# A change to a kernel

A Trainium2 kernel in Tile for eight cores. Each change is traced through the code before it is run; then its result is given, and at the end why.

## The inputs

From the reference program:

~~~python
kernel_name = 'mk_adj_preln_d2_adj_r2_ec9bae'
~~~

The reference program's inputs, by name, type and shape, before any split over the cores:

~~~text
x: bfloat16 [32, 256, 512]
adj: bfloat16 [32, 256, 256]
L0_gnn_router_w: bfloat16 [512, 4]
L0_gnn_router_b: bfloat16 [4]
L0_gnn_expert_w: bfloat16 [4, 512, 512]
L0_gnn_bn_gamma: bfloat16 [4, 512]
L0_gnn_bn_beta: bfloat16 [4, 512]
L1_gnn_Wq: bfloat16 [512, 512]
L1_gnn_Wk: bfloat16 [512, 512]
L1_gnn_Wv: bfloat16 [512, 512]
L1_gnn_Wo: bfloat16 [512, 512]
~~~

## The kernel

This version passes the check below. Lines that stand in the diff are not repeated here, as marked.

~~~python
from concourse import mybir, bass
from concourse.masks import make_identity
from concourse.libnrt import (PhysicalAddress, get_dma_mask_from_physical,
                              logical_to_physical_core_id)
dt = mybir.dt
# ... lines 6 to 11 stand in the diff
SCALE = 512.0 ** -0.5
SHIFT = 10.0
# ... lines 14 to 19 stand in the diff
    out = outs[0]
# ... lines 21 to 41 stand in the diff
        G.dma_start(out=rb[:], in_=ins["L0_gnn_router_b"][:].unsqueeze(0).to_broadcast([128, 4]))
# ... lines 43 to 65 stand in the diff
        V.memset(shift[:], -SHIFT)
        desc = sb.tile([128, 4], f32, name="desc")
        for e in range(4):
            V.memset(desc[:, e:e + 1], float(4 - e))
# ... lines 70 to 260 stand in the diff
                    p = psM("qk_ps")
                    for d in range(2):
# ... lines 263 to 411 stand in the diff
~~~

## The check

Each version is built for the chip and then run in the instruction-level simulator with its race detector on. The run must end, and the outputs must be finite and agree with the reference within bounds. A version can fail by a data race, a semaphore race, a deadlock, NaN or inf, wrong values, a read of memory that it has not written, or a refusal by the build. The simulator fills memory that was never written with NaN and refuses most reads of bytes that still belong to an earlier tile. Tile gives a tile its slot at its first write; tiles of one tag take their slots in the order in which the code first writes them, while other ready work may be reordered; a deadlock over slots is found when the kernel is built. The race detector takes semaphore waits and drains, with what follows from them, as order. Queue order serves between TensorE's matmuls and transposes, except in the row-tile case below; on another engine it does not order a compute instruction's write after an earlier compute instruction's read, whatever the distance. It also counts as data races, when nothing orders them, two engines on one PSUM bank and 32-partition quadrant, reads included; two matmuls from different row tiles of one tiling mode into one bank and quadrant; and two Pool instructions in which different Q7 cores both read or both write the same 16 partitions, the cores being counted from each operand's start partition. A wait on an engine's compute instruction covers its earlier compute instructions. Most reads of SBUF or PSUM bytes last written under another tensor's name are refused, padding included.

## Change 1, to the kernel above

~~~diff
--- before.py
+++ after.py
@@ -6,6 +6,7 @@
 AF = mybir.ActivationFunctionType
 ALU = mybir.AluOpType
 AX = mybir.AxisListType
+ET = mybir.EngineType
 bf, f32, i32 = dt.bfloat16, dt.float32, dt.int32
 GROUPS = [list(range(8))]
 B = 4
@@ -14,6 +15,9 @@
 def input_shard_spec():
     s = ("core_a", "core_b", "hbm")
     return {"x": (s, None, None), "adj": (s, None, None)}
+def pull(gen, n):
+    for _ in range(n):
+        next(gen, None)
 def kernel(tc, ins, outs):
     nc = tc.nc
     x, adj = ins["x"], ins["adj"]
@@ -21,21 +25,28 @@
     V, S, G, T = nc.vector, nc.scalar, nc.gpsimd, nc.tensor
     with tc.sbuf_pool(name="sb", bufs=1) as sb, tc.sbuf_pool(name="wk", bufs=2) as wk, \
             tc.psum_pool(name="ps", bufs=2) as ps:
-        def psS():
-            return ps.tile([128, 2, 512], f32, name="psS", tag="S", bufs=2)
+        def psS(name="psS"):
+            return ps.tile([128, 2, 512], f32, name=name, tag="S", bufs=2)
         def psM(name="psM"):
             return ps.tile([128, 512], f32, name=name, tag="M", bufs=2)
         def psO():
             return ps.tile([128, 2, 4, 33], f32, name="psO", tag="O", bufs=2)
         S.preload_act_table_set("natural_log_exp_and_others")
-        xn = [sb.tile([128, 2, 512], bf, name=f"xn{b}", tag=f"xn{b}") for b in range(B)]
+        xn = [sb.tile([128, 2, 512], bf, name=f"xn{b}") for b in range(B)]
         adjT = [sb.tile([128, 2, 256], bf, name=f"adjT{b}") for b in range(B)]
         W = sb.tile([128, 4 * 4 * 512], bf, name="W")
-        xT = [sb.tile([128, 4, 256], bf, name=f"xT{b}") for b in range(B)]
+        wn_all = sb.tile([128, 4 * 4 * 512], bf, name="wn_all")
         for b in range(B):
             nc.sync.dma_start(out=xn[b][:], in_=x[b].rearrange("(t p) d -> p t d", p=128))
-        for b in range(B):
-            nc.sync.dma_start_transpose(out=adjT[b][:], in_=adj[b])
+            nc.scalar.dma_start_transpose(out=adjT[b][:], in_=adj[b])
+        for e in range(4):
+            nc.sync.dma_start(out=W[:, e * 2048:(e + 1) * 2048].rearrange("p (k d) -> p k d", k=4),
+                              in_=ins["L0_gnn_expert_w"][e].rearrange("(k p) d -> p k d", p=128))
+        wT, wn = {}, {}
+        for i, n in enumerate(("Wq", "Wk", "Wv", "Wo")):
+            wT[n] = sb.tile([128, 4, 512], bf, name=n)
+            wn[n] = wn_all[:, 2048 * i:2048 * i + 2048].rearrange("p (o i) -> p o i", o=4)
+            nc.sync.dma_start(out=wn[n], in_=ins["L1_gnn_" + n].rearrange("(o p) i -> p o i", p=128))
         rw = sb.tile([128, 4, 4], bf, name="rw")
         G.dma_start(out=rw[:], in_=ins["L0_gnn_router_w"][:, :].rearrange("(k p) e -> p k e", p=128))
         rb = sb.tile([128, 4], bf, name="rb")
@@ -43,23 +54,14 @@
         gb = sb.tile([32, 128], bf, name="gb")
         G.dma_start(out=gb[0:16, :], in_=ins["L0_gnn_bn_gamma"][:, :].rearrange("e (k p) -> (e k) p", p=128))
         G.dma_start(out=gb[16:32, :], in_=ins["L0_gnn_bn_beta"][:, :].rearrange("e (k p) -> (e k) p", p=128))
-        for e in range(4):
-            S.dma_start(out=W[:, e * 2048:(e + 1) * 2048].rearrange("p (k d) -> p k d", k=4),
-                        in_=ins["L0_gnn_expert_w"][e].rearrange("(k p) d -> p k d", p=128))
-        wT, wn = {}, {}
-        wn_all = sb.tile([128, 4 * 4 * 512], bf, name="wn_all")
-        for n in ("Wq", "Wk", "Wv", "Wo"):
-            wT[n] = sb.tile([128, 4, 512], bf, name=n)
-            wn[n] = wn_all[:, 2048 * len(wn):2048 * len(wn) + 2048].rearrange("p (o i) -> p o i", o=4)
-            nc.sync.dma_start(out=wn[n], in_=ins["L1_gnn_" + n].rearrange("(o p) i -> p o i", p=128))
         ident = sb.tile([128, 128], bf, name="ident")
         make_identity(nc, ident[:])
         ones_m = sb.tile([128, 128], bf, name="ones_m")
         V.memset(ones_m[:], 1.0 / 512.0)
         ones_f = sb.tile([128, 128], f32, name="ones_f")
         V.memset(ones_f[:], 1.0)
-        ones_c = sb.tile([128, 1], bf, name="ones_c")
-        V.memset(ones_c[:], 1.0)
+        one1 = sb.tile([1, 1], bf, name="one1")
+        V.memset(one1[:], 1.0)
         eps = sb.tile([128, 1], f32, name="eps")
         V.memset(eps[:], 1e-5)
         shift = sb.tile([128, 1], f32, name="shift")
@@ -70,191 +72,263 @@
         Vg = [sb.tile([128, 2, 16, 33], bf, name=f"Vg{b}") for b in range(B)]
         for b in range(B):
             G.memset(Vg[b][:, :, :, 32:33], 1.0)
+        rw2 = sb.tile([128, 4, 8], f32, name="rw2")
+        G.tensor_copy(rw2[:].rearrange("p e (k c) -> p e k c", c=2),
+                      rw[:].rearrange("p k e -> p e k").unsqueeze(3).to_broadcast([128, 4, 4, 2]))
         h = [sb.tile([128, 2, 512], bf, name=f"h{b}", tag=f"h{b}") for b in range(B)]
-        for b in range(B):
+        adjS = [sb.tile([128, 2, 256], bf, name=f"adjS{b}") for b in range(B)]
+        rhl = [sb.tile([128, 2, 2], bf, name=f"rhl{b}") for b in range(B)]
+        Gt = [sb.tile([128, 4, 256], bf, name=f"Gt{b}", tag=f"Gt{b}") for b in range(B)]
+        hs_ps = psM("hs_ps")
+        idx = [sb.tile([128, 2], i32, name=f"idx{q}") for q in range(2)]
+        oh = sb.tile([128, 4, 4], f32, name="oh")
+        def ln1(b):
             st = wk.tile([128, 2, 6], f32, name="st1")
             mv = wk.tile([128, 2, 2], f32, name="mv1")
             rs = wk.tile([128, 2], f32, name="rs1")
-            nb = wk.tile([128, 2], f32, name="nb1")
             for t in range(2):
                 V.bn_stats(st[:, t, :], xn[b][:, t, :])
                 V.bn_aggr(mv[:, t, :], st[:, t, :])
             S.activation(rs[:], mv[:, :, 1], AF.Ln, bias=eps[:])
             S.activation(rs[:], rs[:], AF.Exp, scale=-0.5)
-            V.scalar_tensor_tensor(nb[:], mv[:, :, 0], -1.0, rs[:], op0=ALU.mult, op1=ALU.mult)
             for t in range(2):
-                S.activation(h[b][:, t, :], xn[b][:, t, :], AF.Relu, scale=rs[:, t:t + 1], bias=nb[:, t:t + 1])
-        Gt = [sb.tile([128, 4, 256], bf, name=f"Gt{b}", tag=f"Gt{b}") for b in range(B)]
-        hs_ps = psM("hs_ps")
-        for b in range(B):
-            for k in range(4):
-                for m in range(2):
-                    T.matmul(hs_ps[:, b * 4 + k:b * 4 + k + 1], lhsT=h[b][:, m, k * 128:(k + 1) * 128],
-                             rhs=ones_c[:], start=(m == 0), stop=(m == 1))
-            g_ps = psS()
+                V.tensor_scalar(h[b][:, t, :], xn[b][:, t, :], mv[:, t, 0:1], 0.0, op0=ALU.subtract, op1=ALU.max)
+            for t in range(2):
+                G.tensor_scalar(adjS[b][:, t, :], adjT[b][:, t, :], rs[:, t:t + 1], None, op0=ALU.mult)
+            G.tensor_copy(rhl[b][:, :, 0], rs[:])
+            G.tensor_tensor(rhl[b][:, :, 1], rs[:], rhl[b][:, :, 0], ALU.subtract)
+        def gmat(b):
+            g_ps = psS("g_ps")
             for k in range(4):
                 for m in range(2):
                     T.matmul(g_ps[:, k // 2, (k % 2) * 256:(k % 2) * 256 + 256],
-                             lhsT=h[b][:, m, k * 128:(k + 1) * 128], rhs=adjT[b][:, m, :],
+                             lhsT=h[b][:, m, k * 128:(k + 1) * 128], rhs=adjS[b][:, m, :],
                              start=(m == 0), stop=(m == 1))
+            for k in range(4):
+                c = (b * 4 + k) * 2
+                for m in range(2):
+                    T.matmul(hs_ps[:, c:c + 2], lhsT=h[b][:, m, k * 128:(k + 1) * 128],
+                             rhs=rhl[b][:, m, :], start=(m == 0), stop=(m == 1))
             for j in range(2):
-                eng = V.tensor_copy if j == 0 else S.copy
-                eng(Gt[b][:, 2 * j:2 * j + 2, :].rearrange("p a n -> p (a n)"), g_ps[:, j, :])
-        hs = sb.tile([128, 4, 4], f32, name="hs")
-        V.tensor_copy(hs[:].rearrange("p b k -> p (b k)"), hs_ps[:, 0:16])
-        pr = sb.tile([128, 4, 4, 4], f32, name="pr")
-        V.tensor_tensor(pr[:], hs[:].unsqueeze(2).to_broadcast([128, 4, 4, 4]),
-                        rw[:].rearrange("p k e -> p e k").unsqueeze(1).to_broadcast([128, 4, 4, 4]), ALU.mult)
-        prs = sb.tile([128, 16], f32, name="prs")
-        V.tensor_reduce(prs[:].rearrange("p (b e) -> p b e", b=4), pr[:], axis=AX.X, op=ALU.add)
-        sc_ps = psM("sc_ps")
-        T.matmul(sc_ps[:, 0:16], lhsT=ones_f[:], rhs=prs[:], start=True, stop=True)
-        sc = sb.tile([128, 4, 4], f32, name="sc")
-        V.scalar_tensor_tensor(sc[:], sc_ps[:, 0:16].rearrange("p (b e) -> p b e", b=4), 1.0 / 256.0,
-                               rb[:].unsqueeze(1).to_broadcast([128, 4, 4]), op0=ALU.mult, op1=ALU.add)
-        mx = sb.tile([128, 4], f32, name="mx")
-        V.tensor_reduce(mx[:], sc[:], axis=AX.X, op=ALU.max)
-        eq = sb.tile([128, 4, 4], f32, name="eq")
-        V.tensor_tensor(eq[:], sc[:], mx[:].unsqueeze(2).to_broadcast([128, 4, 4]), ALU.is_ge)
-        V.tensor_tensor(eq[:], eq[:], desc[:].unsqueeze(1).to_broadcast([128, 4, 4]), ALU.mult)
-        m2 = sb.tile([128, 4], f32, name="m2")
-        V.tensor_reduce(m2[:], eq[:], axis=AX.X, op=ALU.max)
-        idx = sb.tile([128, 4], i32, name="idx")
-        V.tensor_scalar(idx[:], m2[:], -2048.0, 4.0 * 2048.0, op0=ALU.mult, op1=ALU.add)
-        oh = sb.tile([128, 4, 4], f32, name="oh")
-        V.tensor_tensor(oh[:], eq[:], m2[:].unsqueeze(2).to_broadcast([128, 4, 4]), ALU.is_equal)
-        gt_ps = ps.tile([128, 32], bf, name="gt_ps", tag="M", bufs=2)
-        T.transpose(gt_ps[:], gb[:], ident[0:32, 0:32])
-        gbT = sb.tile([128, 32], f32, name="gbT")
-        V.tensor_copy(gbT[:], gt_ps[:])
+                S.copy(Gt[b][:, 2 * j:2 * j + 2, :].rearrange("p a n -> p (a n)"), g_ps[:, j, :])
+        def router(q):
+            pr = wk.tile([128, 2, 4, 8], f32, name="pr")
+            V.tensor_tensor(pr[:], hs_ps[:, q * 16:q * 16 + 16].rearrange("p (b k) -> p b k", b=2).unsqueeze(2)
+                            .to_broadcast([128, 2, 4, 8]),
+                            rw2[:].unsqueeze(1).to_broadcast([128, 2, 4, 8]), ALU.mult)
+            prs = wk.tile([128, 2, 4], f32, name="prs")
+            V.tensor_reduce(prs[:], pr[:], axis=AX.X, op=ALU.add)
+            sc_ps = psM("sc_ps")
+            T.matmul(sc_ps[:, 0:8], lhsT=ones_f[:], rhs=prs[:].rearrange("p b e -> p (b e)"), start=True, stop=True)
+            sc = wk.tile([128, 2, 4], f32, name="sc")
+            V.scalar_tensor_tensor(sc[:], sc_ps[:, 0:8].rearrange("p (b e) -> p b e", b=2), 1.0 / 256.0,
+                                   rb[:].unsqueeze(1).to_broadcast([128, 2, 4]), op0=ALU.mult, op1=ALU.add)
+            mx = wk.tile([128, 2], f32, name="mx")
+            V.tensor_reduce(mx[:], sc[:], axis=AX.X, op=ALU.max)
+            eq = wk.tile([128, 2, 4], f32, name="eq")
+            V.tensor_tensor(eq[:], sc[:], mx[:].unsqueeze(2).to_broadcast([128, 2, 4]), ALU.is_ge)
+            V.tensor_tensor(eq[:], eq[:], desc[:].unsqueeze(1).to_broadcast([128, 2, 4]), ALU.mult)
+            m2 = wk.tile([128, 2], f32, name="m2")
+            V.tensor_reduce(m2[:], eq[:], axis=AX.X, op=ALU.max)
+            V.tensor_scalar(idx[q][:], m2[:], -2048.0, 4.0 * 2048.0, op0=ALU.mult, op1=ALU.add)
+            V.tensor_tensor(oh[:, 2 * q:2 * q + 2], eq[:], m2[:].unsqueeze(2).to_broadcast([128, 2, 4]), ALU.is_equal)
         outT = [sb.tile([128, 4, 256], bf, name=f"outT{b}") for b in range(B)]
-        st2 = sb.tile([128, B, 4, 6], f32, name="st2")
-        for b in range(B):
-            off = T.value_load(idx[0:1, b:b + 1], min_val=0, max_val=3 * 2048)
-            o_ps = psS()
+        pay = sb.tile([128, 4, 8], f32, name="pay")
+        def expert(b):
+            off = T.value_load(idx[b // 2][0:1, b % 2:b % 2 + 1], min_val=0, max_val=3 * 2048)
+            o_ps = psS("o_ps")
+            st2 = wk.tile([128, 4, 6], f32, name="st2")
             for j in range(4):
                 for k in range(4):
                     T.matmul(o_ps[:, j // 2, (j % 2) * 256:(j % 2) * 256 + 256],
                              lhsT=W[:, bass.ds(off + (k * 512 + j * 128), 128)], rhs=Gt[b][:, k, :],
                              start=(k == 0), stop=(k == 3))
             for j in range(4):
-                V.bn_stats(st2[:, b, j, :], o_ps[:, j // 2, (j % 2) * 256:(j % 2) * 256 + 256])
+                V.bn_stats(st2[:, j, :], o_ps[:, j // 2, (j % 2) * 256:(j % 2) * 256 + 256])
             for j in range(2):
                 S.copy(outT[b][:, 2 * j:2 * j + 2, :].rearrange("p a n -> p (a n)"), o_ps[:, j, :])
-        ss = sb.tile([128, B, 2, 4], f32, name="ss")
-        tmp = sb.tile([128, B, 4, 2], f32, name="tmp")
-        me = st2[:].rearrange("p b j (s c) -> p (b j) s c", c=3)
-        tmp_v = tmp[:].rearrange("p b j s -> p (b j) s")
-        V.tensor_tensor(tmp_v, me[:, :, :, 1], me[:, :, :, 1], ALU.mult)
-        V.scalar_tensor_tensor(tmp_v, tmp_v, 128.0, me[:, :, :, 2], op0=ALU.mult, op1=ALU.add)
-        V.tensor_tensor(ss[:, :, 1, :], tmp[:, :, :, 0], tmp[:, :, :, 1], ALU.add)
-        V.tensor_tensor(ss[:, :, 0, :], st2[:, :, :, 1], st2[:, :, :, 4], ALU.add)
-        V.tensor_scalar(ss[:, :, 0, :], ss[:, :, 0, :], 128.0, None, op0=ALU.mult)
-        con = sb.tile([128, 4, 8, 4], f32, name="con")
-        for e in range(4):
-            V.tensor_tensor(con[:, e], ss[:].rearrange("p b s j -> p (s j) b"),
-                            oh[:, :, e].unsqueeze(1).to_broadcast([128, 8, 4]), ALU.mult)
-        pay = sb.tile([128, 36], f32, name="pay")
-        V.tensor_reduce(pay[:, 0:32], con[:].rearrange("p e s b -> p (e s) b"), axis=AX.X, op=ALU.add)
-        V.tensor_reduce(pay[:, 32:36], oh[:].rearrange("p b e -> p e b"), axis=AX.X, op=ALU.add)
-        allp = sb.tile([128, 8, 36], f32, name="allp")
-        with tc.collective(replica_groups=GROUPS, shared_outs=[allp[:]], sems=1) as cc:
-            inc = cc.remote_dma_broadcast_einops(allp[:], pay[:], remote_sem=cc.sems[0],
-                                                 repeat="R p f -> S p R f")
-            cc.wait_inc(cc.sems[0], inc, acquire=[allp[:]])
-        tot = sb.tile([128, 36], f32, name="tot")
-        V.tensor_reduce(tot[:], allp[:].rearrange("p r f -> p f r"), axis=AX.X, op=ALU.add)
-        cnt = sb.tile([128, 4], f32, name="cnt")
-        V.tensor_scalar(cnt[:], tot[:, 32:36], 256.0, 1.0, op0=ALU.mult, op1=ALU.max)
-        V.reciprocal(cnt[:], cnt[:])
-        mom = sb.tile([128, 4, 8], f32, name="mom")
-        V.tensor_tensor(mom[:], tot[:, 0:32].rearrange("p (e s) -> p e s", e=4),
-                        cnt[:].unsqueeze(2).to_broadcast([128, 4, 8]), ALU.mult)
-        var = sb.tile([128, 4, 4], f32, name="var")
-        V.tensor_tensor(var[:], mom[:, :, 0:4], mom[:, :, 0:4], ALU.mult)
-        V.tensor_tensor(var[:], mom[:, :, 4:8], var[:], ALU.subtract)
-        V.tensor_scalar(var[:], var[:], 1e-5, 1e-30, op0=ALU.add, op1=ALU.max)
-        S.activation(var[:], var[:], AF.Ln)
-        S.activation(var[:], var[:], AF.Exp, scale=-0.5)
-        AB = sb.tile([128, 4, 8], f32, name="AB")
-        V.tensor_tensor(AB[:, :, 0:4], var[:], gbT[:, 0:16].rearrange("p (e k) -> p e k", e=4), ALU.mult)
-        t3 = sb.tile([128, 4, 4], f32, name="t3")
-        V.tensor_tensor(t3[:], mom[:, :, 0:4], AB[:, :, 0:4], ALU.mult)
-        V.tensor_tensor(AB[:, :, 4:8], gbT[:, 16:32].rearrange("p (e k) -> p e k", e=4), t3[:], ALU.subtract)
-        sel = sb.tile([128, B, 8, 4], f32, name="sel")
-        for b in range(B):
-            V.tensor_tensor(sel[:, b], AB[:].rearrange("p e s -> p s e"),
-                            oh[:, b, :].unsqueeze(1).to_broadcast([128, 8, 4]), ALU.mult)
+            me = st2[:].rearrange("p j (s c) -> p j s c", c=3)
+            tq = wk.tile([128, 4, 2], f32, name="tq")
+            ss = wk.tile([128, 2, 4], f32, name="ss")
+            V.tensor_tensor(ss[:, 0, :], me[:, :, 0, 1], me[:, :, 1, 1], ALU.add)
+            V.tensor_tensor(tq[:], me[:, :, :, 1], me[:, :, :, 1], ALU.mult)
+            V.scalar_tensor_tensor(tq[:], me[:, :, :, 2], 1.0 / 128.0, tq[:], op0=ALU.mult, op1=ALU.add)
+            V.tensor_tensor(ss[:, 1, :], tq[:, :, 0], tq[:, :, 1], ALU.add)
+            s8 = ss[:].rearrange("p s j -> p (s j)").unsqueeze(1).to_broadcast([128, 4, 8])
+            o8 = oh[:, b, :].unsqueeze(2).to_broadcast([128, 4, 8])
+            if b == 0:
+                V.tensor_tensor(pay[:], s8, o8, ALU.mult)
+            else:
+                con = wk.tile([128, 4, 8], f32, name="con")
+                V.tensor_tensor(con[:], s8, o8, ALU.mult)
+                V.tensor_tensor(pay[:], pay[:], con[:], ALU.add)
+        ln1(0)
+        gmat(0)
+        ln1(1)
+        gmat(1)
+        ln1(2)
+        gmat(2)
+        router(0)
+        ln1(3)
+        gmat(3)
+        expert(0)
+        router(1)
+        expert(1)
+        expert(2)
+        cntl = sb.tile([128, 4], f32, name="cntl")
+        V.tensor_reduce(cntl[:], oh[:].rearrange("p b e -> p e b"), axis=AX.X, op=ALU.add)
+        expert(3)
+        allc = sb.tile([128, 8, 4], f32, name="allc")
+        allp = sb.tile([128, 8, 32], f32, name="allp")
         abb = sb.tile([128, B, 8], f32, name="abb")
-        V.tensor_reduce(abb[:].rearrange("p b s -> p (b s)"), sel[:].rearrange("p b s e -> p (b s) e"),
-                        axis=AX.X, op=ALU.add)
-        for i, n in enumerate(("Wq", "Wk", "Wv", "Wo")):
-            w_ps = ps.tile([128, 4, 512], bf, name="w_ps", tag="S", bufs=2)
-            for o in range(4):
-                for k in range(4):
-                    T.transpose(w_ps[:, k, o * 128:(o + 1) * 128], wn[n][:, o, k * 128:(k + 1) * 128], ident[:])
-            if i % 2 == 0:
-                S.copy(wT[n][:], w_ps[:])
-            else:
-                V.tensor_copy(wT[n][:], w_ps[:])
-        for b in range(B):
-            x_ps = ps.tile([128, 4, 256], bf, name="x_ps", tag="M", bufs=2)
-            for t in range(2):
-                for k in range(4):
-                    T.transpose(x_ps[:, k, t * 128:(t + 1) * 128], xn[b][:, t, k * 128:(k + 1) * 128], ident[:])
-            if b % 2 == 0:
-                S.copy(xT[b][:], x_ps[:])
-            else:
-                V.tensor_copy(xT[b][:], x_ps[:])
+        xT = [sb.tile([128, 4, 256], bf, name=f"xT{b}") for b in range(B)]
         eb = [sb.tile([128, 512], bf, name=f"eb{b}") for b in range(B)]
-        for b in range(B):
-            S.activation(eb[b][:], adjT[b][:].rearrange("p m n -> p (m n)"), AF.Exp, scale=2.0, bias=shift[:])
+        with tc.collective(replica_groups=GROUPS, shared_outs=[allc[:], allp[:]], sems=2) as cc:
+            inc0 = cc.remote_dma_broadcast_einops(allc[:], cntl[:], remote_sem=cc.sems[0],
+                                                  repeat="R p f -> S p R f")
+            inc1 = cc.remote_dma_broadcast_einops(allp[:], pay[:].rearrange("p e s -> p (e s)"),
+                                                  remote_sem=cc.sems[1], repeat="R p f -> S p R f")
+            cc.wait_inc(cc.sems[0], inc0, acquire=[allc[:]])
+            cnt = sb.tile([128, 4], f32, name="cnt")
+            V.tensor_reduce(cnt[:], allc[:].rearrange("p r e -> p e r"), axis=AX.X, op=ALU.add)
+            V.tensor_scalar(cnt[:], cnt[:], 256.0, 1.0, op0=ALU.mult, op1=ALU.max)
+            V.reciprocal(cnt[:], cnt[:])
+            ohw = sb.tile([128, 4, 4], f32, name="ohw")
+            V.scalar_tensor_tensor(ohw[:], oh[:], 128.0, cnt[:].unsqueeze(1).to_broadcast([128, 4, 4]),
+                                   op0=ALU.mult, op1=ALU.mult)
+            gt_ps = ps.tile([128, 2, 4, 4], bf, name="gt_ps", tag="M", bufs=2)
+            T.transpose(gt_ps[:].rearrange("p c e k -> p (c e k)"), gb[:], ident[0:32, 0:32])
+            gbT = sb.tile([128, 2, 4, 4], f32, name="gbT")
+            V.tensor_copy(gbT[:], gt_ps[:])
+            gbb = sb.tile([128, 2, B, 4], f32, name="gbb")
+            gsel = sb.tile([128, B, 4, 4], f32, name="gsel")
+            for c in range(2):
+                V.tensor_tensor(gsel[:], gbT[:, c].rearrange("p e k -> p k e").unsqueeze(1)
+                                .to_broadcast([128, B, 4, 4]),
+                                oh[:].unsqueeze(2).to_broadcast([128, B, 4, 4]), ALU.mult)
+                V.tensor_reduce(gbb[:, c], gsel[:], axis=AX.X, op=ALU.add)
+            for i, n in enumerate(("Wq", "Wk", "Wv", "Wo")):
+                w_ps = ps.tile([128, 4, 512], bf, name="w_ps", tag="S", bufs=2)
+                for o in range(4):
+                    for k in range(4):
+                        T.transpose(w_ps[:, k, o * 128:(o + 1) * 128], wn[n][:, o, k * 128:(k + 1) * 128], ident[:])
+                if i % 2 == 0:
+                    S.copy(wT[n][:], w_ps[:])
+                else:
+                    V.tensor_copy(wT[n][:], w_ps[:])
+            for b in range(B):
+                x_ps = ps.tile([128, 4, 256], bf, name="x_ps", tag="M", bufs=2)
+                for t in range(2):
+                    for k in range(4):
+                        T.transpose(x_ps[:, k, t * 128:(t + 1) * 128], xn[b][:, t, k * 128:(k + 1) * 128], ident[:])
+                if b % 2 == 0:
+                    S.copy(xT[b][:], x_ps[:])
+                else:
+                    V.tensor_copy(xT[b][:], x_ps[:])
+            for b in range(B):
+                S.activation(eb[b][:], adjT[b][:].rearrange("p m n -> p (m n)"), AF.Exp, scale=2.0, bias=shift[:])
+            cc.wait_inc(cc.sems[1], inc1, acquire=[allp[:]])
+            tot = sb.tile([128, 4, 8], f32, name="tot")
+            V.tensor_reduce(tot[:].rearrange("p e s -> p (e s)"), allp[:].rearrange("p r f -> p f r"),
+                            axis=AX.X, op=ALU.add)
+            sel = sb.tile([128, B, 8, 4], f32, name="sel")
+            V.tensor_tensor(sel[:], tot[:].rearrange("p e s -> p s e").unsqueeze(1).to_broadcast([128, B, 8, 4]),
+                            ohw[:].unsqueeze(2).to_broadcast([128, B, 8, 4]), ALU.mult)
+            mom = sb.tile([128, B, 2, 4], f32, name="mom")
+            V.tensor_reduce(mom[:].rearrange("p b s j -> p b (s j)"), sel[:], axis=AX.X, op=ALU.add)
+            var = sb.tile([128, B, 4], f32, name="var")
+            V.tensor_tensor(var[:], mom[:, :, 0], mom[:, :, 0], ALU.mult)
+            V.tensor_tensor(var[:], mom[:, :, 1], var[:], ALU.subtract)
+            S.activation(var[:], var[:], AF.Ln, bias=eps[:])
+            S.activation(var[:], var[:], AF.Exp, scale=-0.5)
+            V.tensor_tensor(abb[:, :, 0:4], var[:], gbb[:, 0], ALU.mult)
+            V.tensor_tensor(var[:], mom[:, :, 0], abb[:, :, 0:4], ALU.mult)
+            V.tensor_tensor(abb[:, :, 4:8], gbb[:, 1], var[:], ALU.subtract)
         recv = [sb.tile([128, 8, 1024], bf, name=f"recv{b}")[:] for b in range(B - 2)]
         recv += [t[:].rearrange("p (r f) -> p r f", r=8) for t in (wn_all, W)]
-        def store(b):
-            cc.wait_inc(cc.sems[b], incs[b], acquire=[recv[b]])
-            for r in range(8):
-                nc.sync.dma_start(out=out[4 * r + b].rearrange("(t p) d -> p t d", p=128),
-                                  in_=recv[b][:, r].rearrange("p (t d) -> p t d", t=2))
-        incs = {}
-        with tc.collective(replica_groups=GROUPS, shared_outs=recv, sems=B) as cc:
-            yt, ons, avq = {}, {}, {}
-            rcs = sb.tile([128, B, 4, 2, 4], f32, name="rcs")
-            x1s = [sb.tile([128, 4, 256], bf, name=f"x1T{b}", tag=f"Gt{b}") for b in range(B)]
-            qTs = [sb.tile([128, 4, 256], bf, name=f"qT{b}") for b in range(B)]
-            kTs = [sb.tile([128, 4, 256], bf, name=f"kT{b}") for b in range(B)]
-            h2s = {}
+        rcs = sb.tile([128, B, 4, 2, 4], f32, name="rcs")
+        x1s = [sb.tile([128, 4, 256], bf, name=f"x1T{b}", tag=f"Gt{b}") for b in range(B)]
+        qTs = [sb.tile([128, 4, 256], bf, name=f"qT{b}") for b in range(B)]
+        kTs = [sb.tile([128, 4, 256], bf, name=f"kT{b}") for b in range(B)]
+        hr, rrow, rcol, avq, ons, ys = {}, {}, {}, {}, {}, {}
+        with tc.collective(replica_groups=GROUPS, shared_outs=recv, sems=B + 1) as cc:
+            cc.wait_entry_barrier(synchronizes=recv)
+            def send(c, b, lo, hi):
+                y = ys[b]
+                t0, t1 = lo // 512, hi // 512
+                def view(o):
+                    return o.rearrange("(t p) d -> p t d", p=128)[:, t0:t1]
+                nc.sync.dma_start(out=view(out[b]), in_=y[:, t0:t1])
+                for arm in tc.SwitchCoreId([ET.Pool, ET.SP], n=128):
+                    r = arm.logical % 8
+                    if r == 0:
+                        cc.wait_inc(cc.sems[c], 3 * 16 + 4 * 8, acquire=[recv[b]])
+                        for rr in range(1, 8):
+                            nc.sync.dma_start(out=view(out[4 * rr + b]),
+                                              in_=recv[b][:, rr, lo:hi].rearrange("p (t d) -> p t d", d=512))
+                    else:
+                        dst = logical_to_physical_core_id(arm.logical - r, arm.node_id_4, trn_type="TRN2")
+                        pa = PhysicalAddress.from_phys(dst)
+                        cc.remote_dma(recv[b][:, r, lo:hi], y[:, t0:t1].rearrange("p t d -> p (t d)"),
+                                      remote_sem=cc.sems[c], pid=pa.pnc, routing_id=pa.rid,
+                                      dma_engine_mask=get_dma_mask_from_physical(arm.pa.phys, dst))
             def make_x1(b):
                 x1T = x1s[b]
-                e = V if b == 0 else G
-                for j in range(4):
-                    e.tensor_scalar(x1T[:, j, :], outT[b][:, j, :], abb[:, b, j:j + 1],
-                                    abb[:, b, 4 + j:5 + j], op0=ALU.mult, op1=ALU.add)
-                e.tensor_scalar(x1T[:], x1T[:], 0.0, None, op0=ALU.max)
-                e.tensor_tensor(x1T[:], x1T[:], xT[b][:], ALU.add)
+                a = [abb[:, b, j:j + 1] for j in range(8)]
+                if b < 2:
+                    for j in range(4):
+                        if b == 0 and j < 2:
+                            V.tensor_scalar(x1T[:, j, :], outT[b][:, j, :], a[j], a[4 + j],
+                                            op0=ALU.mult, op1=ALU.add)
+                        else:
+                            S.activation(x1T[:, j, :], outT[b][:, j, :], AF.Relu, scale=a[j], bias=a[4 + j])
+                    if b == 0:
+                        V.tensor_scalar(x1T[:, 0:2], x1T[:, 0:2], 0.0, None, op0=ALU.max)
+                    for j in range(2):
+                        V.tensor_tensor(x1T[:, 2 * j:2 * j + 2], x1T[:, 2 * j:2 * j + 2],
+                                        xT[b][:, 2 * j:2 * j + 2], ALU.add)
+                else:
+                    for j in range(4):
+                        G.tensor_scalar(x1T[:, j, :], outT[b][:, j, :], a[j], a[4 + j], op0=ALU.mult, op1=ALU.add)
+                    G.tensor_scalar(x1T[:], x1T[:], 0.0, None, op0=ALU.max)
+                    G.tensor_tensor(x1T[:], x1T[:], xT[b][:], ALU.add)
+            def fsum(dst_ps, src, b):
+                if b == 0:
+                    for k in range(4):
+                        T.matmul(dst_ps, lhsT=ones_m[:], rhs=src[:, k, :], start=(k == 0), stop=(k == 3))
+                    return
+                s1 = wk.tile([128, 2, 256], bf, name="s1")
+                V.tensor_tensor(s1[:], src[:, 0:2, :], src[:, 2:4, :], ALU.add)
+                s2 = wk.tile([128, 256], bf, name="s2")
+                V.tensor_tensor(s2[:], s1[:, 0, :], s1[:, 1, :], ALU.add)
+                T.matmul(dst_ps, lhsT=ones_m[:], rhs=s2[:], start=True, stop=True)
             def norm2(b):
-                x1T = x1s[b]
                 ln_ps = psM("ln_ps")
-                for k in range(4):
-                    T.matmul(ln_ps[:, 0:256], lhsT=ones_m[:], rhs=x1T[:, k, :], start=(k == 0), stop=(k == 3))
+                fsum(ln_ps[:, 0:256], x1s[b], b)
+                mean = wk.tile([128, 256], bf, name="mean")
+                S.copy(mean[:], ln_ps[:, 0:256])
+                yield
                 xc = wk.tile([128, 4, 256], bf, name="xc")
-                V.tensor_tensor(xc[:], x1T[:], ln_ps[:, 0:256].unsqueeze(1).to_broadcast([128, 4, 256]),
-                                ALU.subtract)
+                V.tensor_tensor(xc[:], x1s[b][:], mean[:].unsqueeze(1).to_broadcast([128, 4, 256]), ALU.subtract)
+                hr[b] = wk.tile([128, 4, 256], bf, name="hr")
+                V.tensor_scalar(hr[b][:], xc[:], 0.0, None, op0=ALU.max)
                 yield
                 sq = wk.tile([128, 4, 256], bf, name="sq")
                 S.activation(sq[:], xc[:], AF.Square)
-                V.tensor_scalar(xc[:], xc[:], 0.0, None, op0=ALU.max)
                 yield
                 va_ps = psM("va_ps")
-                for k in range(4):
-                    T.matmul(va_ps[:, 0:256], lhsT=ones_m[:], rhs=sq[:, k, :], start=(k == 0), stop=(k == 3))
+                fsum(va_ps[:, 0:256], sq, b)
                 rl = wk.tile([128, 256], f32, name="rl")
                 S.activation(rl[:], va_ps[:, 0:256], AF.Ln, bias=eps[:])
-                rb2 = wk.tile([128, 256], bf, name="rb2")
-                S.activation(rb2[:], rl[:], AF.Exp, scale=-0.5)
-                yield
-                h2 = h2s[b] = wk.tile([128, 4, 256], bf, name="h2")
-                V.tensor_tensor(h2[:], xc[:], rb2[:].unsqueeze(1).to_broadcast([128, 4, 256]), ALU.mult)
+                rrow[b] = wk.tile([128, 256], bf, name="rrow")
+                S.activation(rrow[b][:], rl[:], AF.Exp, scale=-0.5)
+                yield
+                rc_ps = psM("rc_ps")
+                for m in range(2):
+                    T.matmul(rc_ps[:, m:m + 1], lhsT=rrow[b][0:1, m * 128:(m + 1) * 128], rhs=one1[:],
+                             start=True, stop=True)
+                rcol[b] = wk.tile([128, 2], f32, name="rcol")
+                V.tensor_copy(rcol[b][:], rc_ps[:, 0:2])
                 yield
             def qk(b, d2):
                 for dst, wn_ in ((qTs[b], "Wq"), (kTs[b], "Wk")):
@@ -263,149 +337,175 @@
                         for k in range(4):
                             T.matmul(p[:, d * 256:d * 256 + 256],
                                      lhsT=wT[wn_][:, k, (2 * d2 + d) * 128:(2 * d2 + d + 1) * 128],
-                                     rhs=h2s[b][:, k, :], start=(k == 0), stop=(k == 3))
+                                     rhs=hr[b][:, k, :], start=(k == 0), stop=(k == 3))
                         if d == 0:
                             yield
-                    V.tensor_copy(dst[:, 2 * d2:2 * d2 + 2, :].rearrange("p a n -> p (a n)"), p[:])
+                    V.tensor_tensor(dst[:, 2 * d2:2 * d2 + 2, :], p[:].rearrange("p (a n) -> p a n", a=2),
+                                    rrow[b][:].unsqueeze(1).to_broadcast([128, 2, 256]), ALU.mult)
                     yield
             def vproj(b):
                 for m in range(2):
                     p = psM("v_ps")
                     for k in range(4):
-                        T.matmul(p[:], lhsT=h2s[b][:, k, m * 128:(m + 1) * 128], rhs=wT["Wv"][:, k, :],
+                        T.matmul(p[:], lhsT=hr[b][:, k, m * 128:(m + 1) * 128], rhs=wT["Wv"][:, k, :],
                                  start=(k == 0), stop=(k == 3))
                         if k == 1:
                             yield
-                    S.copy(Vg[b][:, m, :, 0:32], p[:].rearrange("p (h d) -> p h d", h=16))
+                    S.activation(Vg[b][:, m, :, 0:32], p[:].rearrange("p (h d) -> p h d", h=16), AF.Copy,
+                                 scale=rcol[b][:, m:m + 1])
                     yield
             def qkv(b):
                 yield from qk(b, 0)
                 yield from vproj(b)
                 yield from qk(b, 1)
+            LAST = 8 * (B - 1)
             def scores(i):
-                b, g, pr_ = i // 8, i // 2 % 4, i % 2
+                b = i // 8
                 sp = psS()
-                for m in range(2):
-                    for hh in range(2):
-                        r0 = 32 * (2 * pr_ + hh)
-                        T.matmul(sp[:, hh, m * 256:(m + 1) * 256],
-                                 lhsT=kTs[b][r0:r0 + 32, g, m * 128:(m + 1) * 128],
-                                 rhs=qTs[b][r0:r0 + 32, g, :], start=True, stop=True)
+                if i < LAST:
+                    g, pr_ = i // 2 % 4, i % 2
+                    for m in range(2):
+                        for hh in range(2):
+                            r0 = 32 * (2 * pr_ + hh)
+                            T.matmul(sp[:, hh, m * 256:(m + 1) * 256],
+                                     lhsT=kTs[b][r0:r0 + 32, g, m * 128:(m + 1) * 128],
+                                     rhs=qTs[b][r0:r0 + 32, g, :], start=True, stop=True)
+                else:
+                    nh, g = i % 8 // 4, i % 4
+                    for m in range(2):
+                        for hl in (0, 2, 1, 3):
+                            c = (hl % 2 * 2 + m) * 128
+                            T.matmul(sp[:, hl // 2, c:c + 128],
+                                     lhsT=kTs[b][32 * hl:32 * hl + 32, g, m * 128:(m + 1) * 128],
+                                     rhs=qTs[b][32 * hl:32 * hl + 32, g, nh * 128:nh * 128 + 128],
+                                     start=True, stop=True)
                 pt = wk.tile([128, 2, 512], bf, name="pt", bufs=4)
                 S.activation(pt[:], sp[:], AF.Exp, scale=SCALE)
                 p2 = wk.tile([128, 2, 512], bf, name="p2", bufs=4)
                 avq[i] = (pt, p2)
             def bias(i):
                 pt, p2 = avq[i]
-                e = G if i % 4 == 3 and i < 30 else V
-                e.tensor_tensor(p2[:], pt[:], eb[i // 8][:].unsqueeze(1).to_broadcast([128, 2, 512]), ALU.mult)
+                e = G if i % 4 == 3 and i < 28 else V
+                if i < LAST:
+                    e.tensor_tensor(p2[:], pt[:], eb[i // 8][:].unsqueeze(1).to_broadcast([128, 2, 512]), ALU.mult)
+                else:
+                    nh = i % 8 // 4
+                    e.tensor_tensor(p2[:].rearrange("p a (b m n) -> p (a b) m n", b=2, m=2),
+                                    pt[:].rearrange("p a (b m n) -> p (a b) m n", b=2, m=2),
+                                    eb[i // 8][:].rearrange("p (m n) -> p m n", m=2)[:, :, nh * 128:nh * 128 + 128]
+                                    .unsqueeze(1).to_broadcast([128, 4, 2, 128]), ALU.mult)
             def av(i):
-                b, g, pr_ = i // 8, i // 2 % 4, i % 2
+                b = i // 8
                 p2 = avq.pop(i)[1]
-                if pr_ == 0:
-                    avq["o"] = psO()
                 if i % 8 == 0:
                     ons[b] = wk.tile([128, 2, 512], bf, name="on")
-                op, on = avq["o"], ons[b]
-                for hh in range(2):
-                    hl = 2 * pr_ + hh
-                    for n in range(2):
+                on = ons[b]
+                if i < LAST:
+                    g, pr_ = i // 2 % 4, i % 2
+                    if pr_ == 0:
+                        avq["o"] = psO()
+                    op = avq["o"]
+                    for hh in range(2):
+                        hl = 2 * pr_ + hh
+                        for n in range(2):
+                            for m in range(2):
+                                T.matmul(op[:, n, hl, :],
+                                         lhsT=p2[:, hh, m * 256 + n * 128:m * 256 + n * 128 + 128],
+                                         rhs=Vg[b][:, m, 4 * g + hl, :], start=(m == 0), stop=(m == 1))
+                    if pr_ == 1:
+                        V.reciprocal(rcs[:, b, g], op[:, :, :, 32])
+                        V.tensor_tensor(on[:, :, g * 128:(g + 1) * 128].rearrange("p n (h d) -> p n h d", h=4),
+                                        op[:, :, :, 0:32],
+                                        rcs[:, b, g].unsqueeze(3).to_broadcast([128, 2, 4, 32]), ALU.mult)
+                else:
+                    nh, g = i % 8 // 4, i % 4
+                    op = psO()
+                    for hl in range(4):
                         for m in range(2):
-                            T.matmul(op[:, n, hl, :],
-                                     lhsT=p2[:, hh, m * 256 + n * 128:m * 256 + n * 128 + 128],
+                            c = (hl % 2 * 2 + m) * 128
+                            T.matmul(op[:, 0, hl, :], lhsT=p2[:, hl // 2, c:c + 128],
                                      rhs=Vg[b][:, m, 4 * g + hl, :], start=(m == 0), stop=(m == 1))
-                if pr_ == 1:
-                    V.reciprocal(rcs[:, b, g], op[:, :, :, 32])
-                    V.tensor_tensor(on[:, :, g * 128:(g + 1) * 128].rearrange("p n (h d) -> p n h d", h=4),
-                                    op[:, :, :, 0:32],
-                                    rcs[:, b, g].unsqueeze(3).to_broadcast([128, 2, 4, 32]), ALU.mult)
-            def epilogue(b):
+                    V.reciprocal(rcs[:, b, g, nh], op[:, 0, :, 32])
+                    V.tensor_tensor(on[:, nh, g * 128:(g + 1) * 128].rearrange("p (h d) -> p h d", h=4),
+                                    op[:, 0, :, 0:32], rcs[:, b, g, nh].unsqueeze(2).to_broadcast([128, 4, 32]),
+                                    ALU.mult)
+            def epilogue(b, tiles, c):
                 on = ons[b]
-                t_ps = ps.tile([128, 4, 256], bf, name="t_ps", tag="M", bufs=2)
-                for g in range(4):
-                    for n in range(2):
-                        T.transpose(t_ps[:, g, n * 128:(n + 1) * 128], on[:, n, g * 128:(g + 1) * 128], ident[:])
-                oT = wk.tile([128, 4, 256], bf, name="oT")
+                n0, nt = tiles[0], len(tiles)
+                t_ps = ps.tile([128, 4, nt * 128], bf, name="t_ps", tag="M", bufs=2)
+                for n in tiles:
+                    for g in range(4):
+                        T.transpose(t_ps[:, g, (n - n0) * 128:(n - n0) * 128 + 128],
+                                    on[:, n, g * 128:(g + 1) * 128], ident[:])
+                oT = wk.tile([128, 4, nt * 128], bf, name="oT")
                 V.tensor_copy(oT[:], t_ps[:])
                 yield
-                y = yt[b] = sb.tile([128, 2, 512], bf, name=f"y{b}", tag=f"h{b}")
-                for n in range(2):
+                if b not in ys:
+                    ys[b] = sb.tile([128, 2, 512], bf, name=f"y{b}", tag=f"h{b}")
+                for n in tiles:
                     p = psM("y_ps")
                     for k in range(4):
                         T.matmul(p[:, k * 128:(k + 1) * 128], lhsT=x1s[b][:, k, n * 128:(n + 1) * 128], rhs=ident[:],
                                  start=(k == 0), stop=False)
                     for k in range(4):
-                        T.matmul(p[:], lhsT=oT[:, k, n * 128:(n + 1) * 128], rhs=wT["Wo"][:, k, :],
+                        T.matmul(p[:], lhsT=oT[:, k, (n - n0) * 128:(n - n0) * 128 + 128], rhs=wT["Wo"][:, k, :],
                                  start=False, stop=(k == 3))
                         if k == 1:
                             yield
-                    S.copy(y[:, n, :], p[:])
+                    S.copy(ys[b][:, n, :], p[:])
                     yield
-                if b < B - 1:
-                    incs[b] = cc.remote_dma_broadcast_einops(recv[b], y[:].rearrange("p t d -> p (t d)"),
-                                                             remote_sem=cc.sems[b], repeat="R p f -> S p R f")
-                    if b > 0:
-                        store(b - 1)
-            def pull(gen, n):
-                for _ in range(n):
-                    next(gen, None)
-            for b in range(B):
+                send(c, b, n0 * 512, (n0 + nt) * 512)
+                yield
+            for b in range(2):
                 make_x1(b)
-            E_ = mybir.EngineType
-            with tc.manual_schedule(engines={E_.PE, E_.Activation, E_.DVE}):
-                pull(norm2(0), 99)
+            with tc.manual_schedule(engines={ET.PE, ET.Activation, ET.DVE, ET.SP}):
+                n0 = norm2(0)
+                pull(n0, 2)
                 q0 = qkv(0)
-                pull(q0, 8)
+                pull(q0, 1)
+                pull(n0, 99)
+                for b in range(2, B):
+                    make_x1(b)
+                pull(q0, 7)
                 ln = norm2(1)
                 scores(0)
                 pull(ln, 1)
                 scores(1)
                 pull(q0, 99)
                 pull(ln, 99)
-                side, early = None, []
-                for i in range(32):
+                e = None
+                for i in range(8 * B):
                     b, s = i // 8, i % 8
                     if s == 0:
                         p = qkv(b + 1) if b + 1 < B else iter(())
                         ln = norm2(b + 2) if b + 2 < B else iter(())
-                        e = None
-                    if s == 3 and b > 0:
-                        e = epilogue(b - 1)
                     if i >= 2:
                         scores(i)
                     if i >= 1:
                         bias(i - 1)
+                    if s == 3 and b > 0:
+                        e = epilogue(b - 1, (0, 1), b - 1)
+                    if i == LAST + 6:
+                        pull(e, 99)
+                        e = epilogue(B - 1, (0,), B - 1)
                     if e is not None:
                         pull(e, 1 if s == 3 else 2)
                         pull(p, 1)
                     else:
                         pull(p, 2 if s < 3 else 3)
-                    if s >= 4:
+                    if s >= 3:
                         pull(ln, 1)
                     if i >= 2:
                         av(i - 2)
                     if s == 7:
                         pull(p, 99)
                         pull(ln, 99)
-                        if e is not None:
+                        if e is not None and b + 1 < B:
                             pull(e, 99)
-                bias(31)
-                av(30)
-                av(31)
-                pull(epilogue(B - 1), 99)
-            store(B - 2)
-            b, y = B - 1, yt[B - 1]
-            nc.sync.dma_start(out=out[b].rearrange("(t p) d -> p t d", p=128), in_=y[:])
-            for arm in tc.SwitchCoreId([mybir.EngineType.Pool, mybir.EngineType.SP], n=128):
-                r = arm.logical % 8
-                if r == 0:
-                    cc.wait_inc(cc.sems[b], 3 * 16 + 4 * 8, acquire=[recv[b]])
-                    for rr in range(1, 8):
-                        nc.sync.dma_start(out=out[4 * rr + b].rearrange("(t p) d -> p t d", p=128),
-                                          in_=recv[b][:, rr].rearrange("p (t d) -> p t d", t=2))
-                else:
-                    dst = logical_to_physical_core_id(arm.logical - r, arm.node_id_4, trn_type="TRN2")
-                    pa = PhysicalAddress.from_phys(dst)
-                    cc.remote_dma(recv[b][:, r], y[:].rearrange("p t d -> p (t d)"), remote_sem=cc.sems[b],
-                                  pid=pa.pnc, routing_id=pa.rid,
-                                  dma_engine_mask=get_dma_mask_from_physical(arm.pa.phys, dst))
+                            e = None
+                bias(8 * B - 1)
+                av(8 * B - 2)
+                pull(e, 1)
+                av(8 * B - 1)
+                pull(e, 99)
+                pull(epilogue(B - 1, (1,), B), 99)
~~~

### Trace

1. Hunks in order.
   - Helpers: `ET`, `pull`, named `psS`.
   - Loads: `adjT` transposes move to the ACT queue; `W` and `wn_all` move to SP.
   - Constants: `one1`, `rw2`; new per-batch tiles: `adjS`, `rhl`.
   - Front end: split into `ln1`, `gmat`, `router`, `expert`; `idx` becomes two tiles; `hs_ps` holds 32 columns.
   - Statistics: two broadcasts, `allc` and `allp`, on `sems=2`.
   - Output: `send` per batch, `sems=B + 1`, with an entry barrier.
   - Attention: `hr`, `rrow`, `rcol` replace `h2`; the last batch is split by node half in `scores`, `bias`, `av`, `epilogue`.

2. PSUM space. Tag S is 2 × 4096 B, or 4 banks. Tag M is 2 banks. Tag O is 2·4·33·4 = 1056 B, so one bank each and 2 banks. The total is 8 of 8. `w_ps` is 4·512·2 = 4096 B and `x_ps` is 2048 B, so both fit their tags.

3. SBUF space, in bytes with small tiles rounded to 32.
   - `xn` 8192, `adjT` 4096, `W`, `wn_all` and `wT` 49152: 61440.
   - Small constants up to `desc`: 1472.
   - `Vg` 8448, `rw2` 128, `h` 8192, `adjS` 4096, `rhl` 128, `Gt` 8192, `idx` and `oh` 128: running total 92224.
   - `outT` 8192, `pay`, `cntl` and `allc` 288, `allp` 1024, `abb` 128, `xT` 8192, `eb` 4096: 114144.
   - Collective temporaries 1440, `recv` 32768, `rcs` 512, `qT` and `kT` 16384: 165248.
   - `wk`: small tiles 1664, attention tiles 2 × 13856 = 27712, `pt` and `p2` 16384: 45760.
   - The sum is 211008. The Trainium skill's SBUF page gives about 208 KiB usable, which is 212992. About 1.9 KiB is left, so no refusal follows from the count.

4. Router. For b=1, k=3, `c = (b * 4 + k) * 2` is 14, so `router(0)` reads columns 0 to 15, all written by `gmat(0)` and `gmat(1)`. `router(1)` reads 16 to 31 after `gmat(3)`. Each pair is closed by m=0, m=1 before the next `start`, which clears bits and not data. `rw2` repeats each weight for the high and low parts, matching `rhl`. `idx[q]` is 8192 − 2048·(4−e) = 2048e, and `expert(0)` follows `router(0)`. Does `sc_ps` starve beside `hs_ps`? One M slot stays free, which suffices.

5. Statistics. `ss` holds sums of half means and of M2/128 + mean². `ohw` multiplies by 128 over 256·count, which restores the former scale. `AF.Ln, bias=eps[:]` replaces the clamp. `gbb` is selected with the same `oh`. `pay` is written whole at b == 0 before being added to. No wrong value appears here.

6. M slots across generator yields, as a deadlock question. `qk` or `vproj` may hold one `p` over a yield. `epilogue` holds `y_ps` at k == 1, but from s=3 its pulls are 1, 2, 2: `t_ps` done, first tile done, second tile done. It therefore holds nothing when `ln` is pulled. `norm2` reads each M tile before yielding. At most two are live, so the slots suffice.

7. Start-up. `pull(n0, 2)` writes `hr[0]`; `pull(q0, 1)` runs the d=0 matmuls only. `pull(n0, 99)` then writes `rrow[0]` and `rcol[0]` before the scaled evacuations. Eight pulls cover the first `qk` (4) and `vproj` (4), so `scores(0)` has its operands. `hr[b+2]` reuses the slot of `hr[b]`, whose `qkv(b)` ended a block earlier.

8. Sending. Semaphore indices run 0, 1, 2, then 3 and 4 for the two halves, within `B + 1`. Other cores never wait for core 0's arm, so no cycle of waits shows. The halves touch `[0:512]` and `[512:1024]` separately. At i=30, `av(27)` ran at i=29, so `on[:, 0]` is complete for `epilogue(B - 1, (0,), B - 1)`. `e` survives s == 7 in the last block because of `b + 1 < B`.

9. `scores` for i < 24. For pr_=0, hh=0 reads rows 0 to 31 into bank 0, and hh=1 reads rows 32 to 63 into bank 1. Each bank of `sp` sees one row tile; m only changes columns. The next user of the slot waits for the `Exp` read. This form is clean.

10. `scores` for i = 24, g=0, nh=0, m=0, over `(0, 2, 1, 3)`:
   - hl=0: rows 0–31, `sp[:, 0]`, columns 0–127.
   - hl=2: rows 64–95, `sp[:, 1]`, columns 0–127.
   - hl=1: rows 32–63, `sp[:, 0]`, columns 256–383.
   - hl=3: rows 96–127, `sp[:, 1]`, columns 256–383.

   Each row of `sp` is 512 f32, exactly one bank. So hl=0 and hl=1, from different 32-row tiles, write one bank, and each output spans all 128 partitions and hence all four quadrants. Do disjoint columns save it? The skill's PSUM page says different row tiles cannot access one bank at the same time, and that software must synchronise them; disjoint columns are no exemption there.

11. Is there an order between those two matmuls? Both have `kTs` and `qTs` ready, and no read of `sp` lies between them; the first is the `Exp` after all eight. The matmul between them goes to another bank on a third row tile and carries no wait on the first. Tile gives two TensorE instructions queue order only, and for these two row tiles in one bank that does not serve. Alternating banks in `(0, 2, 1, 3)` spaces the pair but orders nothing. The same pair recurs for m=1, for bank 1 (hl=2 and hl=3), and for i = 25 to 31.

12. Remaining places. `av` for the last batch contracts over 128 partitions, so it uses no row tiles. Its columns `(hl % 2 * 2 + m) * 128` match `scores`, and `bias` views (b m n) the same way. Values would be right if the writes did not collide.

13. Weighing. The front end, statistics, slots and sends close. The SBUF total is tight but fits. The row-tile pair in the last batch's `scores` is unordered on every schedule, since program order is its only link. The forecast is a data race reported at the first `scores` of batch 3, as two row tiles in one PSUM bank.

Verdict before the run: it fails with a data race (chance of passing: 6 in 100).

### Result

The version failed with a data race.

~~~text
concourse.bass_interp.WorkerRaceCondition: Worker process crashed during simulation: 1 (exit code 1), 2 (exit code 1), 3 (exit code 1), 4 (exit code 1), 5 (exit code 1), 6 (exit code 1), 7 (exit code 1), 8 (exit code 1)
Worker 1 raised bass_rust.PsumBankConflict: PSUM bank conflict (core 0): PE WRITE(psS_2040) and the earlier PE WRITE(psS_2040) both use PSUM bank 2, partitions 0-31, and nothing orders them: the earlier instruction is PE instruction #1458 and engine PE is only synchronized with PE instructions through #1392. PSUM collision: two Tensor Engine matmuls from different row tiles (stationary operands at SBUF partitions 0 and 32, tiling mode 32x128) write the same PSUM bank quadrant (partitions 0-127 and 0-127) without ordering. The PE array runs different row tiles of one tiling mode concurrently; o [cut]
Prior Instruction I-2041 :  PE Matmult wait:S[Activation_88]>=91 out=[dt.float32@psS_2040_set:[[1024, 128], [1, 128]]] in=[dt.bfloat16@qT3_708_set:[[1024, 32], [1, 128]], dt.bfloat16@kT3_712_set:[[1024, 32], [1, 128]]] start_tensor_calc=True stop_tensor_calc=True tile_size=(32, 128) tile_position=(0, 0) ldweights=False  layer=timed_kernel
Current Instruction I-2043 :  PE Matmult out=[dt.float32@psS_2040_set+256:[[1024, 128], [1, 128]]] in=[dt.bfloat16@qT3_708_set+32768:[[1024, 32], [1, 128]], dt.bfloat16@kT3_712_set+32768:[[1024, 32], [1, 128]]] start_tensor_calc=True stop_tensor_calc=True tile_size=(32, 128) tile_position=(32, 0) ldweights=False  layer=timed_kernel
Prior Instruction Traceback:
File "kernel.py", line 483, in kernel
scores(i)
File "kernel.py", line 378, in scores
T.matmul(sp[:, hl // 2, c:c + 128],
~~~

## Trying a fix

Steps 10 and 11 found this: `psS_2040`, bank 2, is written by I-2041 (row tile 0) and I-2043 (row tile 32, offset 256), unordered. A repair must keep one row tile per bank, in `scores` and the matching `av`; the message is cut.

~~~diff
--- before.py
+++ after.py
@@ -372,11 +372,13 @@
                                      rhs=qTs[b][r0:r0 + 32, g, :], start=True, stop=True)
                 else:
-                    nh, g = i % 8 // 4, i % 4
+                    nh, gp, pr_ = i % 8 // 4, i % 4 // 2, i % 2
                     for m in range(2):
-                        for hl in (0, 2, 1, 3):
-                            c = (hl % 2 * 2 + m) * 128
-                            T.matmul(sp[:, hl // 2, c:c + 128],
-                                     lhsT=kTs[b][32 * hl:32 * hl + 32, g, m * 128:(m + 1) * 128],
-                                     rhs=qTs[b][32 * hl:32 * hl + 32, g, nh * 128:nh * 128 + 128],
+                        for u in range(4):
+                            g, hh = 2 * gp + u // 2, u % 2
+                            r0 = 32 * (2 * pr_ + hh)
+                            c = (u // 2 * 2 + m) * 128
+                            T.matmul(sp[:, hh, c:c + 128],
+                                     lhsT=kTs[b][r0:r0 + 32, g, m * 128:(m + 1) * 128],
+                                     rhs=qTs[b][r0:r0 + 32, g, nh * 128:nh * 128 + 128],
                                      start=True, stop=True)
                 pt = wk.tile([128, 2, 512], bf, name="pt", bufs=4)
@@ -419,15 +421,19 @@
                                         rcs[:, b, g].unsqueeze(3).to_broadcast([128, 2, 4, 32]), ALU.mult)
                 else:
-                    nh, g = i % 8 // 4, i % 4
+                    nh, gp, pr_ = i % 8 // 4, i % 4 // 2, i % 2
                     op = psO()
-                    for hl in range(4):
+                    for u in range(4):
+                        g, hh = 2 * gp + u // 2, u % 2
                         for m in range(2):
-                            c = (hl % 2 * 2 + m) * 128
-                            T.matmul(op[:, 0, hl, :], lhsT=p2[:, hl // 2, c:c + 128],
-                                     rhs=Vg[b][:, m, 4 * g + hl, :], start=(m == 0), stop=(m == 1))
-                    V.reciprocal(rcs[:, b, g, nh], op[:, 0, :, 32])
-                    V.tensor_tensor(on[:, nh, g * 128:(g + 1) * 128].rearrange("p (h d) -> p h d", h=4),
-                                    op[:, 0, :, 0:32], rcs[:, b, g, nh].unsqueeze(2).to_broadcast([128, 4, 32]),
-                                    ALU.mult)
+                            c = (u // 2 * 2 + m) * 128
+                            T.matmul(op[:, 0, u, :], lhsT=p2[:, hh, c:c + 128],
+                                     rhs=Vg[b][:, m, 4 * g + 2 * pr_ + hh, :], start=(m == 0), stop=(m == 1))
+                    rc = rcs[:, b, i % 4, nh]
+                    V.reciprocal(rc, op[:, 0, :, 32])
+                    ov = on[:, nh, gp * 256:(gp + 1) * 256].rearrange("p (a h d) -> p a h d", a=2, h=4)
+                    V.tensor_tensor(ov[:, :, 2 * pr_:2 * pr_ + 2, :],
+                                    op[:, 0, :, 0:32].rearrange("p (a h) d -> p a h d", a=2),
+                                    rc.rearrange("p (a h) -> p a h", a=2).unsqueeze(3)
+                                    .to_broadcast([128, 2, 2, 32]), ALU.mult)
             def epilogue(b, tiles, c):
                 on = ons[b]
~~~

Each step now takes two groups and one pair of row tiles, so bank `hh` gets only one row tile, and a reused slot waits for its `Exp`. Four steps still fill all 16 heads of a node half, before its epilogue. The `bias` view is unchanged and no space is added. The new risks are the four-dimensional views in `av` and a later fault in the sends, which the first race hid; both seem modest. Chance of passing: 80 in 100.

The patched version passed the check.

The run confirms the regrouped `scores` and `av` together; neither hunk ran alone, and the patched version was not run on a chip. The patch cures the fault by placement and adds no wait. The try says that a repair must keep one row tile per bank; that is too strict, since an order between the two row tiles' writes would also serve. Each last-batch step now uses two row tiles instead of four. The node-half split and the separate sends stay. The printed code shows no other place to mend.

## Why change 1 failed

The deciding rule is that queue order does not serve between TensorE matmuls from different row tiles of one tiling mode that write one PSUM bank and quadrant. The check states it, and the Trainium skill's PSUM page leaves that ordering to software. Before the change every batch used the pr_/hh form, with one row tile per bank of a tile and the `Exp` read before its next use.

A chip can meet the fault too: for two row tiles of one tiling mode in one bank and quadrant, that page reports error 1004 at four or more fp32 columns per matmul, and each of these writes 128.

The trace in hindsight. The forecast before the first run was right, by the right cause. Steps 10 and 11 decided it, and the named pair is exactly the first one traced. One slip in step 1 did not bear on the verdict: `wn_all` does not move to SP, since its loads were on `nc.sync` before the change too; only the `W` loads left the ACT queue. Step 9's reading of the pr_/hh layout is what the repair extends to the last batch. No second fault was named. The patched version keeps the front end, statistics, sends and the tight SBUF sum of steps 3 to 8, so on the simulator those doubts close; the failing run alone stopped at the last batch's scores and showed nothing of its final sends.

To carry over. When matmuls that use row tiles are regrouped, list for each PSUM bank and 32-partition quadrant the operand start partitions of the matmuls that write it between two reads; two different row tiles of one tiling mode need a synchronisation, and disjoint columns or an intervening matmul to another bank provide none.
